# A change to a kernel

A Trainium2 kernel in Tile for eight cores. Each change is traced through the code before it is run; then its result is given, and at the end why.

## The inputs

From the reference program:

~~~python
kernel_name = 'mk_cond_seq_d1_seqx_r2_8215a7'
~~~

The reference program's inputs, by name, type and shape, before any split over the cores:

~~~text
x: bfloat16 [4, 1024, 512]
cond_1024: bfloat16 [4, 512]
L0_cond_g1: bfloat16 [1]
L0_cond_g2: bfloat16 [1]
L0_cond_gq: bfloat16 [1]
L0_cond_gk: bfloat16 [1]
L0_cond_Wqkv: bfloat16 [1536, 512]
L0_cond_bqkv: bfloat16 [1536]
L0_cond_Wproj: bfloat16 [512, 512]
L0_cond_bproj: bfloat16 [512]
L0_cond_Wfc1: bfloat16 [2048, 512]
L0_cond_bfc1: bfloat16 [2048]
L0_cond_Wfc2: bfloat16 [512, 2048]
L0_cond_bfc2: bfloat16 [512]
L0_cond_Wada: bfloat16 [3072, 512]
L0_cond_bada: bfloat16 [3072]
~~~

## The kernel

This version passes the check below.

~~~python
from contextlib import ExitStack
import concourse.bass as bass
import concourse.tile as tile
from concourse import mybir
from concourse.libnrt import (
    get_dma_mask_from_physical,
    logical_to_physical_core_id,
    PhysicalAddress,
)
from concourse.masks import make_identity
BF = mybir.dt.bfloat16
F32 = mybir.dt.float32
AF = mybir.ActivationFunctionType
ALU = mybir.AluOpType
I32 = mybir.dt.int32
ET = mybir.EngineType
D = 512
HD = 32
DM = 2048
T = 1024
CH = 256
NCH = 2
GROUPS = [list(range(8))]
def input_shard_spec() -> dict[str, tuple]:
    eight = ("core_a", "core_b", "hbm")
    return {"L0_cond_Wfc1": (eight, None), "L0_cond_Wfc2": (None, eight)}
def _bits(mask):
    return bin(mask).count("1")
def kernel(tc: tile.TileContext, ins: dict, outs: list) -> None:
    nc = tc.nc
    out = outs[0]
    x = ins["x"]
    cond = ins["cond_1024"]
    W = {k[len("L0_cond_"):]: v for k, v in ins.items() if k.startswith("L0_cond_")}
    pid = nc.partition_id()
    hh = pid % 2
    bb = pid // 2
    consts = tc.sbuf_pool(name="consts", bufs=1)
    sb = tc.sbuf_pool(name="sb", bufs=2)
    ps_sc = tc.psum_pool(name="ps_sc", bufs=2)
    ps_av = tc.psum_pool(name="ps_av", bufs=1)
    ps_m = tc.psum_pool(name="ps_m", bufs=2)
    with consts as cp, sb as sp, ps_sc as psc, ps_av as pav, ps_m as pm, nc.allow_low_precision(
        reason="bf16 storage"
    ):
        out_own = cp.tile([128, 4, D], BF, name="out_own")
        out_all = cp.tile([128, 8, 4, D], BF, name="out_all")
        w1T = cp.tile([128, 8, 4, 256], BF, name="w1T")
        w2T = cp.tile([128, 8, 2, D], BF, name="w2T")
        o_recv = [cp.tile([128, 2, CH], BF, name=f"o_recv{c}") for c in range(NCH)]
        o_send = [cp.tile([128, 2, CH], BF, name=f"o_send{c}") for c in range(NCH)]
        _body(tc, nc, locals())
def _body(tc, nc, env):
    g = dict(env)
    (cp, sp, psc, pav, pm) = (g["cp"], g["sp"], g["psc"], g["pav"], g["pm"])
    x, cond, W, out = g["x"], g["cond"], g["W"], g["out"]
    pid, hh, bb = g["pid"], g["hh"], g["bb"]
    w1T, w2T, o_recv, o_send, out_own, out_all = (
        g["w1T"], g["w2T"], g["o_recv"], g["o_send"], g["out_own"], g["out_all"])
    stack = ExitStack()
    stack2 = ExitStack()
    cc = stack.enter_context(tc.collective(
        replica_groups=GROUPS, shared_outs=[w1T[:], w2T[:]] + [t[:] for t in o_recv],
        sems=2 + NCH))
    w_sem, ex_sem = cc.sems[:2], cc.sems[2:2 + NCH]
    warm = cp.tile([128, 8], F32, name="warm")
    nc.vector.memset(warm[:], 0.0)
    nc.scalar.activation(warm[:], warm[:], AF.Tanh)
    c_r = cp.tile([4, 128], BF, name="c_r")
    nc.sync.dma_start(
        out=c_r[:], in_=cond[bass.ds(bb, 1), :].rearrange("o (t p) -> (o t) p", p=128))
    c_b = cp.tile([128, D], BF, name="c_b")
    vec = cp.tile([128, 128], BF, name="vec")
    nc.vector.memset(vec[:], 0.0)
    gsc = cp.tile([1, 4], BF, name="gsc")
    xv = x.rearrange("b (h t) d -> (b h) t d", h=2)
    xn = [cp.tile([128, 4, D], BF, name=f"xn{i}") for i in range(2)]
    for i in range(2):
        nc.sync.dma_start(
            out=xn[0][:, 2 * i:2 * i + 2, :],
            in_=xv[bass.ds(pid, 1), 256 * i:256 * i + 256].rearrange("o (n p) d -> p (o n) d", p=128))
        if i == 0:
            nc.sync.dma_start(out=c_b[:], in_=cond[bass.ds(bb, 1), :].broadcast_to([128, D]))
    wada = [cp.tile([128, 8, D], BF, name="wada0"), cp.tile([128, 16, D], BF, name="wada1")]
    wadv = W["Wada"].rearrange("(t p) d -> p t d", p=128)
    nc.scalar.dma_start(out=wada[0][:, 4:8, :], in_=wadv[:, 4:8, :])
    nc.scalar.dma_start(out=wada[0][:, 0:4, :], in_=wadv[:, 0:4, :])
    nc.sync.dma_start(
        out=xn[1][:],
        in_=xv[bass.ds(bb * 2 + 1 - hh, 1)].rearrange("o (n p) d -> p (o n) d", p=128))
    wq = cp.tile([128, 6, D], BF, name="wq")
    wqv = W["Wqkv"].rearrange("(s h t p) d -> s h p t d", s=3, h=2, p=128)
    R_BADA, R_BQ, R_BPROJ, R_B1, R_B2 = 16, 40, 44, 48, 64
    rowsv = lambda a: a.rearrange("(t p) -> t p", p=128)
    bqv = W["bqkv"].rearrange("(s h t p) -> s h t p", s=3, h=2, p=128)
    ident = cp.tile([128, 128], BF, name="ident")
    make_identity(nc, ident[:])
    nc.gpsimd.dma_start(out=vec[R_BADA:R_BADA + 24, :], in_=rowsv(W["bada"]))
    for i, k in enumerate(("g1", "g2", "gq", "gk")):
        nc.gpsimd.dma_start(out=gsc[0:1, i:i + 1], in_=W[k].rearrange("(o a) -> o a", o=1))
    nc.gpsimd.dma_start(out=vec[R_BPROJ:R_BPROJ + 4, :], in_=rowsv(W["bproj"]))
    nc.gpsimd.dma_start(out=vec[R_B1:R_B1 + 16, :], in_=rowsv(W["bfc1"]))
    nc.gpsimd.dma_start(out=vec[R_B2:R_B2 + 4, :], in_=rowsv(W["bfc2"]))
    for s in range(2):
        nc.scalar.dma_start(
            out=vec[R_BQ + 2 * s:R_BQ + 2 * s + 2, :],
            in_=bqv[s][bass.ds(hh, 1)].rearrange("o t p -> (o t) p"))
    for s in (1, 0, 2):
        nc.sync.dma_start(
            out=wq[:, 2 * s:2 * s + 2, :],
            in_=wqv[s][bass.ds(hh, 1)].rearrange("o p t d -> p (o t) d"))
    bv_b = cp.tile([128, 256], BF, name="bv_b")
    nc.scalar.dma_start(
        out=bv_b[:],
        in_=bqv[2][bass.ds(hh, 1)].rearrange("o t p -> o (t p)").broadcast_to([128, 256]))
    w1n = cp.tile([128, 2, D], BF, name="w1n")
    w2n = cp.tile([128, 4, 256], BF, name="w2n")
    nc.sync.dma_start(out=w1n[:], in_=W["Wfc1"].rearrange("(t p) d -> p t d", p=128))
    nc.sync.dma_start(out=w2n[:], in_=W["Wfc2"].rearrange("(t p) f -> p t f", p=128))
    nc.sync.dma_start(out=wada[1][:], in_=wadv[:, 8:24, :])
    wpn = cp.tile([128, 4, D], BF, name="wpn")
    wpv = W["Wproj"].rearrange("(t p) (h i) -> h p t i", p=128, h=2)
    nc.sync.dma_start(
        out=wpn[:, :, 0:256], in_=wpv[bass.ds(hh, 1)].rearrange("o p t i -> p (o t) i"))
    nc.sync.dma_start(
        out=wpn[:, :, 256:512], in_=wpv[bass.ds(1 - hh, 1)].rearrange("o p t i -> p (o t) i"))
    ones = cp.tile([128, 128], BF, name="ones")
    nc.vector.memset(ones[:], 1.0)
    blk = cp.tile([128, 4], BF, name="blk")
    nc.vector.memset(blk[:], 0.0)
    for r in range(4):
        nc.vector.memset(blk[32 * r:32 * r + 32, r:r + 1], 1.0)
    mhalf = cp.tile([128, 64], F32, name="mhalf")
    nc.vector.memset(mhalf[:], -0.5)
    wz = cp.tile([128, 512], BF, name="wz")
    nc.vector.memset(wz[:], 0.0)
    wps = pav.tile([128, 512], F32, name="wps", tag="po")
    for i in range(16):
        nc.tensor.matmul(wps[:], wz[:, 0:128], wz[:], start=True, stop=True)
    def big_ps(name, shape, dt):
        return psc.tile(shape, dt, name=name, tag="sc")
    def mis_ps(name, shape, dt):
        return pm.tile(shape, dt, name=name, tag="m")
    pc = mis_ps("pc", [128, 4], BF)
    nc.tensor.transpose(pc[:], c_r[:], ident[0:4, 0:4])
    cT = cp.tile([128, 4], F32, name="cT")
    nc.vector.tensor_copy(cT[:], pc[:])
    thT = cp.tile([128, 4], F32, name="thT")
    nc.scalar.activation(thT[:], cT[:], AF.Tanh, scale=0.5)
    nc.vector.tensor_scalar(thT[:], thT[:], 0.5, 0.5, ALU.mult, ALU.add)
    silT = cp.tile([128, 4], BF, name="silT")
    nc.vector.tensor_tensor(silT[:], thT[:], cT[:], ALU.mult)
    sil = cp.tile([128, D], F32, name="sil")
    nc.scalar.activation(sil[:], c_b[:], AF.Tanh, scale=0.5)
    nc.scalar.preload_act_table(AF.Sqrt)
    ada = cp.tile([128, 24], F32, name="ada")
    wadT = cp.tile([128, 2, 4, 512], BF, name="wadT", tag="hT")
    pada = pav.tile([128, 8], F32, name="pada", tag="psu")
    for hf in (1, 0):
        for d2 in range(2):
            pt = mis_ps("pt_wa", [128, 2, 512], BF)
            for e in range(2):
                for t in range(4):
                    dt = 2 * d2 + e
                    nc.tensor.transpose(
                        pt[:, e, t * 128:t * 128 + 128],
                        wada[0][:, 4 * hf + t, dt * 128:dt * 128 + 128], ident[:])
            if d2 == 0:
                nc.vector.tensor_copy(wadT[:, hf, 0:2, :], pt[:])
            else:
                nc.scalar.copy(wadT[:, hf, 2:4, :], pt[:])
        for t in range(4):
            for dt in range(4):
                nc.tensor.matmul(
                    pada[:, 4 * hf + t:4 * hf + t + 1], wadT[:, hf, dt, t * 128:t * 128 + 128],
                    silT[:, dt:dt + 1], start=dt == 0, stop=dt == 3)
    def ada_rows(js):
        for j in js:
            jk = sp.tile([128, D], BF, name="jk")
            nc.vector.scalar_tensor_tensor(
                jk[:], wada[1][:, j - 8, :], 1.0, sil[:], ALU.mult, ALU.mult,
                accum_out=ada[:, j:j + 1])
    ssx = cp.tile([128, 8], F32, name="ssx")
    rsx = cp.tile([128, 8], F32, name="rsx")
    dg = cp.tile([128, 8, 128], BF, name="dg")
    for h in range(2):
        sl = slice(4 * h, 4 * h + 4)
        for i in range(4 * h, 4 * h + 4):
            junk = sp.tile([128, D], BF, name="junk")
            xi = xn[i // 4][:, i % 4, :]
            if i % 4 == 3:
                nc.vector.scalar_tensor_tensor(
                    junk[:], xi, 1.0, xi, ALU.mult, ALU.mult, accum_out=ssx[:, i:i + 1])
            else:
                nc.scalar.activation(junk[:], xi, AF.Square, accum_out=ssx[:, i:i + 1])
        nc.scalar.activation(rsx[:, sl], ssx[:, sl], AF.Sqrt)
        nc.vector.tensor_scalar(rsx[:, sl], rsx[:, sl], 1e-12, None, ALU.max)
        nc.vector.reciprocal(rsx[:, sl], rsx[:, sl])
        for i in range(4 * h, 4 * h + 4):
            nc.vector.tensor_scalar(dg[:, i, :], ident[:], rsx[:, i:i + 1], None, ALU.mult)
    pv = mis_ps("pv", [128, 128], BF)
    nc.tensor.transpose(pv[:], vec[:], ident[:])
    vT = cp.tile([128, 128], F32, name="vT")
    nc.vector.tensor_copy(vT[:], pv[:])
    pg = mis_ps("pg", [128, 4], F32)
    nc.tensor.matmul(pg[:], ones[0:1, :], gsc[0:1, :], start=True, stop=True)
    gS = cp.tile([128, 4], F32, name="gS")
    nc.vector.tensor_copy(gS[:], pg[:])
    c_k = cp.tile([128, 1], F32, name="c_k")
    nc.vector.tensor_scalar(
        c_k[:], gS[:, 2:3], gS[:, 3:4], float(HD) ** 0.5, ALU.mult, ALU.mult)
    rD = float(D) ** 0.5
    sc1 = cp.tile([128, 4], F32, name="sc1")
    sc2 = cp.tile([128, 4], F32, name="sc2")
    def scales(s_t, off, gi):
        nc.vector.tensor_scalar(s_t[:], ada[:, off:off + 4], 1.0, rD, ALU.add, ALU.mult)
        nc.vector.tensor_scalar(s_t[:], s_t[:], gS[:, gi:gi + 1], None, ALU.mult)
    nc.vector.tensor_tensor(ada[:, 0:8], pada[:], vT[:, R_BADA:R_BADA + 8], ALU.add)
    scales(sc1, 4, 0)
    sh1 = ada[:, 0:4]
    wqT = cp.tile([128, 4, 768], BF, name="wqT")
    for dt in range(4):
        pt = mis_ps("pt_wq", [128, 768], BF)
        for j in (2, 3, 0, 1, 4, 5):
            nc.tensor.transpose(
                pt[:, 128 * j:128 * j + 128], wq[:, j, dt * 128:dt * 128 + 128], ident[:])
        if dt % 2 == 0:
            nc.vector.tensor_copy(wqT[:, dt, :], pt[:])
        else:
            nc.scalar.copy(wqT[:, dt, :], pt[:])
    hT = cp.tile([128, 4, T], BF, name="hT", tag="hT")
    for h in range(2):
        for d2 in range(2):
            if h == 0:
                pt = big_ps("pt_h", [128, 2, 512], F32)
                pts_ = [pt[:, 0], pt[:, 1]]
            elif d2 == 0:
                pts_ = [pav.tile([128, 512], F32, name="pt_h2", tag=t_)[:] for t_ in ("po", "psu")]
            else:
                pts_ = [mis_ps("pt_h3", [128, 512], F32)[:] for _ in range(2)]
            for e in range(2):
                dt = 2 * d2 + e
                for i in range(4):
                    nc.tensor.matmul(
                        pts_[e][:, i * 128:i * 128 + 128], xn[h][:, i, dt * 128:dt * 128 + 128],
                        dg[:, 4 * h + i, :], start=True, stop=True)
                if dt % 2 == 0:
                    nc.vector.tensor_scalar(
                        hT[:, dt, h * 512:h * 512 + 512], pts_[e], sc1[:, dt:dt + 1],
                        sh1[:, dt:dt + 1], ALU.mult, ALU.add)
                else:
                    nc.scalar.activation(
                        hT[:, dt, h * 512:h * 512 + 512], pts_[e], AF.Identity,
                        bias=sh1[:, dt:dt + 1], scale=sc1[:, dt:dt + 1])
    qkT = {}
    raw = {}
    sqs = {}
    pool_ins = []
    rnbs = {}
    v_sb = cp.tile([128, 8, 256], BF, name="v_sb")
    def rsqrt(dst, src, w):
        t = sp.tile([128, 64], F32, name="nt")[:, 0:w]
        nc.vector.tensor_scalar(
            t.bitcast(I32), src.bitcast(I32), 1, None, ALU.logical_shift_right)
        nc.vector.tensor_scalar(
            dst.bitcast(I32), t.bitcast(I32), -1, 0x5F3759DF, ALU.mult, ALU.add)
        for _ in range(3):
            nc.vector.tensor_tensor(t, dst, dst, ALU.mult)
            nc.vector.scalar_tensor_tensor(t, t, -0.5, src, ALU.mult, ALU.mult)
            nc.vector.scalar_tensor_tensor(dst, t, 1.5, dst, ALU.add, ALU.mult)
    def qk_mm(gr, s, h, mk):
        if h == 0:
            raw[s, gr] = cp.tile([128, T], BF, name=f"raw{s}{gr}", tag=f"raw{s}")
        pq = mk("pq", [128, 512], F32)
        for dt in range(4):
            nc.tensor.matmul(
                pq[:], wqT[:, dt, 256 * s + 128 * gr:256 * s + 128 * gr + 128],
                hT[:, dt, h * 512:h * 512 + 512], start=dt == 0, stop=dt == 3)
        bcol = vT[:, R_BQ + 2 * s + gr:R_BQ + 2 * s + gr + 1]
        sq = sp.tile([128, 512], BF, name="sq", bufs=4)
        rsl = raw[s, gr][:, h * 512:h * 512 + 512]
        if gr == 0:
            nc.scalar.activation(sq[:], pq[:], AF.Square, bias=bcol)
        nc.vector.tensor_scalar(rsl, pq[:], bcol, None, ALU.add)
        if gr == 1:
            pool_ins.append(nc.gpsimd.tensor_tensor(sq[:], rsl, rsl, ALU.mult))
        sqs[s, gr, h] = sq
    def qk_ss(gr):
        pss = mis_ps("pss", [128, 2, 8, 4], F32)
        for s in (1, 0):
            for i in range(8):
                nc.tensor.matmul(
                    pss[:, s, i, :], sqs[s, gr, i // 4][:, (i % 4) * 128:(i % 4) * 128 + 128],
                    blk[:], start=True, stop=True)
        ssq = cp.tile([128, 64], F32, name="ssq", tag="ssq")
        rn = cp.tile([128, 64], F32, name="rn", tag="rn")
        pssf = pss[:].rearrange("p s a b -> p (s a b)")
        if gr == 0:
            nc.scalar.activation(rn[:], pssf, AF.Sqrt)
            nc.vector.tensor_scalar(rn[:], rn[:], 1e-12, None, ALU.max)
            nc.vector.reciprocal(rn[:], rn[:])
        else:
            nc.vector.tensor_scalar(ssq[:], pssf, 1e-24, None, ALU.max)
            rsqrt(rn[:], ssq[:], 64)
        rnb = cp.tile([128, 2, 8, 4, HD], BF, name=f"rnb{gr}", tag="rnb")
        for s in (1, 0):
            dst = rnb[:, s].rearrange("p a b e -> p (a b) e")
            src = rn[:, 32 * s:32 * s + 32].unsqueeze(2).broadcast_to([128, 32, HD])
            if gr == 0 and s == 0:
                nc.scalar.copy(dst, src)
            else:
                nc.vector.tensor_copy(dst, src)
        rnbs[gr] = rnb
        for s in (0, 1):
            qkT[s, gr] = cp.tile([128, T], BF, name=f"qkT{s}{gr}")
    def qk_norm(gr, s, part, mk):
        tiles = [4 * part + i for i in range(4)] if s == 1 else [
            2 * part, 2 * part + 1, 4 + 2 * part, 5 + 2 * part]
        pb = mk("pb", [128, 2, 256], F32)
        for i, t in enumerate(tiles):
            nc.tensor.matmul(
                pb[:, i // 2, (i % 2) * 128:(i % 2) * 128 + 128],
                rnbs[gr][:, s, t].rearrange("p a e -> p (a e)"), ident[:], start=True, stop=True)
        view = lambda a: (
            a[:, part * 512:part * 512 + 512].rearrange("p (s t) -> p s t", s=2) if s == 1 else
            a[:].rearrange("p (s t) -> p s t", s=2)[:, :, part * CH:(part + 1) * CH])
        rsl, osl = view(raw[s, gr]), view(qkT[s, gr])
        if s == 1:
            return nc.vector.scalar_tensor_tensor(osl, rsl, c_k[:], pb[:], ALU.mult, ALU.mult)
        return nc.vector.tensor_tensor(osl, rsl, pb[:], ALU.mult)
    def v_part(i):
        pvv = mis_ps("pvv", [128, 2, 256], F32)
        for u in range(2):
            kt = 2 * i + u
            for dt in range(4):
                nc.tensor.matmul(
                    pvv[:, u, :], hT[:, dt, kt * 128:kt * 128 + 128], wqT[:, dt, 512:768],
                    start=dt == 0, stop=dt == 3 and i > 0)
            if i < 1:
                nc.tensor.matmul(
                    pvv[:, u, :], ones[0:1, :], bv_b[0:1, :], start=False, stop=True)
        if i < 1:
            nc.scalar.copy(v_sb[:, 2 * i:2 * i + 2, :], pvv[:])
        else:
            nc.vector.tensor_tensor(
                v_sb[:, 2 * i:2 * i + 2, :], pvv[:],
                bv_b[:].unsqueeze(1).broadcast_to([128, 2, 256]), ALU.add)
    incs = []
    def share(i):
        pt = mis_ps("pt_ws", [128, 1024], BF)
        for e in range(8):
            src = (w1n[:, e % 2, (e // 2) * 128:(e // 2) * 128 + 128] if i == 0 else
                   w2n[:, e % 4, (e // 4) * 128:(e // 4) * 128 + 128])
            nc.tensor.transpose(pt[:, e * 128:e * 128 + 128], src, ident[:])
        ws = cp.tile([128, 1024], BF, name=f"ws{i}")
        nc.vector.tensor_copy(ws[:], pt[:])
        dst = (w1T, w2T)[i]
        incs.append(cc.remote_dma_broadcast_einops(
            dst[:].rearrange("p r a b -> p r (a b)"), ws[:],
            remote_sem=w_sem[i], repeat="R p f -> S p R f"))
    pts = {}
    acc = {}
    oos = {}
    def scores(n):
        c, gr, kt = n // 16, n // 8 % 2, n % 8
        qT = qkT[0, gr][:].rearrange("p (s t) -> p s t", s=2)[:, :, c * CH:(c + 1) * CH]
        kT = qkT[1, gr]
        scs = []
        for u in range(2):
            sc = big_ps("sc", [128, 2, 2, CH], F32)
            for w in range(2):
                r = 2 * u + w
                nc.tensor.matmul(
                    sc[:, w], kT[32 * r:32 * r + 32, kt * 128:kt * 128 + 128],
                    qT[32 * r:32 * r + 32], start=True, stop=True)
            scs.append(sc)
        return scs
    def av(n):
        c, gr, kt = n // 16, n // 8 % 2, n % 8
        if kt == 0:
            acc[0] = pav.tile([128, 2, CH], F32, name="po")
            acc[1] = pav.tile([128, 2, CH], F32, name="psu")
        po, psu = acc[0], acc[1]
        for r in range(4):
            nc.tensor.matmul(
                po[32 * r:32 * r + 32], v_sb[:, kt, gr * 128 + 32 * r:gr * 128 + 32 * r + 32],
                pts[n, r // 2][:, r % 2], start=kt == 0, stop=kt == 7,
                tile_position=(0, 32 * r))
        for r in range(4):
            nc.tensor.matmul(
                psu[32 * r:32 * r + 32], ones[:, 0:32],
                pts[n, r // 2][:, r % 2], start=kt == 0, stop=kt == 7,
                tile_position=(0, 32 * r))
        if kt == 7:
            rs = sp.tile([128, 2, CH], F32, name="rs")
            nc.scalar.activation(rs[:], psu[:], AF.Ln)
            nc.scalar.activation(rs[:], rs[:], AF.Exp, scale=-1.0)
            nc.vector.tensor_tensor(o_send[c][:, gr, :], po[:, 1, :], rs[:, 1, :], ALU.mult)
            oo = cp.tile([128, CH], BF, name=f"oo{c}{gr}")
            nc.vector.tensor_tensor(oo[:], po[:, 0, :], rs[:, 0, :], ALU.mult)
            oos[c, gr] = oo
    def step(n):
        if n < 32:
            scs = scores(n)
            for u in range(2):
                pts[n, u] = sp.tile([128, 2, 2, CH], BF, name="pt", bufs=6)
            nc.scalar.activation(pts[n, 0][:], scs[0][:], AF.Exp)
        if n > 0:
            av(n - 1)
        if n < 32:
            nc.scalar.activation(pts[n, 1][:], scs[1][:], AF.Exp)
    def send(c):
        for arm in tc.SwitchCoreId([mybir.EngineType.Pool], n=128):
            pa_ = PhysicalAddress.from_phys(int(arm) ^ 1)
            mask = get_dma_mask_from_physical(int(arm), int(arm) ^ 1)
            cc.remote_dma(
                o_recv[c][:], o_send[c][:], remote_sem=ex_sem[c], pid=pa_.pnc,
                routing_id=pa_.rid, dma_engine_mask=mask)
    def recv(c):
        cc.wait_inc(ex_sem[c], 16, acquire=[o_recv[c][:]])
    gb1 = cp.tile([128, 4], F32, name="gb1")
    gb2 = cp.tile([128, 4], F32, name="gb2")
    gm2b = cp.tile([128, D], F32, name="gm2b")
    sh2 = ada[:, 12:16]
    gm1 = ada[:, 8:12]
    gm2 = ada[:, 20:24]
    def ada_bias(a, b):
        nc.vector.tensor_tensor(ada[:, a:b], ada[:, a:b], vT[:, R_BADA + a:R_BADA + b], ALU.add)
    def late_ada():
        ada_bias(12, 24)
        scales(sc2, 16, 1)
        nc.vector.tensor_tensor(gb2[:], gm2, vT[:, R_B2:R_B2 + 4], ALU.mult)
        gmb = cp.tile([128, 4], BF, name="gmb")
        nc.vector.tensor_copy(gmb[:], gm2)
        pb = mis_ps("pgm", [128, D], F32)
        for t in range(4):
            nc.tensor.matmul(
                pb[:, t * 128:t * 128 + 128], gmb[:, t:t + 1].broadcast_to([128, 128]), ident[:],
                start=True, stop=True)
        nc.vector.tensor_copy(gm2b[:], pb[:])
    wpT = cp.tile([128, 4, D], BF, name="wpT", tag="wq")
    xTb = cp.tile([128, 4, 512], BF, name="xTb", tag="xn1")
    def wp_part(it):
        pt = mis_ps("pt_wp", [128, 2, 512], BF)
        for e in range(2):
            for o in range(4):
                nc.tensor.transpose(
                    pt[:, e, o * 128:o * 128 + 128],
                    wpn[:, o, (2 * it + e) * 128:(2 * it + e) * 128 + 128], ident[:])
        return nc.vector.tensor_copy(wpT[:, 2 * it:2 * it + 2, :], pt[:])
    def x_part(dt):
        pt = mis_ps("pt_x", [128, 512], BF)
        for i in range(4):
            nc.tensor.transpose(
                pt[:, i * 128:i * 128 + 128], xn[0][:, i, dt * 128:dt * 128 + 128], ident[:])
        return nc.vector.tensor_scalar(xTb[:, dt, :], pt[:], gb1[:, dt:dt + 1], None, ALU.add)
    x2s, h2s, gls, us = {}, {}, {}, {}
    def proj(c, o, mk):
        rhs = [oos[c, 0][:], oos[c, 1][:], o_recv[c][:, 0, :], o_recv[c][:, 1, :]]
        if o == 0:
            x2s[c] = cp.tile([128, 4, CH], BF, name=f"x2{c}")
            x2s[c, 1] = cp.tile([128, 4, CH], BF, name=f"sq2{c}", tag="sq2")
        x2, sq2 = x2s[c], x2s[c, 1]
        pp = mk("pp", [128, CH], F32)
        for i in range(4):
            nc.tensor.matmul(
                pp[:], wpT[:, i, o * 128:o * 128 + 128], rhs[i], start=i == 0, stop=i == 3)
        nc.vector.scalar_tensor_tensor(
            x2[:, o, :], pp[:], gm1[:, o:o + 1], xTb[:, o, c * CH:c * CH + CH],
            ALU.mult, ALU.add)
        if c == 0:
            nc.gpsimd.tensor_tensor(sq2[:, o, :], x2[:, o, :], x2[:, o, :], ALU.mult)
        else:
            nc.scalar.activation(sq2[:, o, :], x2[:, o, :], AF.Square)
    rn2b = {}
    def norm2a(c, mk):
        sq2 = x2s[c, 1]
        p2 = mk("p2", [128, 2], F32)
        for i in range(2):
            for dt in range(4):
                nc.tensor.matmul(
                    p2[:, i:i + 1], sq2[:, dt, i * 128:i * 128 + 128], ones[:, 0:1],
                    start=dt == 0, stop=dt == 3)
        ss2 = cp.tile([128, 2], F32, name=f"ss2{c}")
        nc.vector.tensor_scalar(ss2[:], p2[:], 1e-24, None, ALU.max)
        rn2 = cp.tile([128, 2], F32, name=f"rn2{c}")
        rsqrt(rn2[:], ss2[:], 2)
        rn2b[c] = cp.tile([128, 2], BF, name=f"rn2b{c}")
        nc.vector.tensor_copy(rn2b[c][:], rn2[:])
    def norm2b(c, mk):
        x2 = x2s[c]
        pb2 = mk("pb2", [128, CH], F32)
        for i in range(2):
            nc.tensor.matmul(
                pb2[:, i * 128:i * 128 + 128], rn2b[c][:, i:i + 1].broadcast_to([128, 128]),
                ident[:], start=True, stop=True)
        h2 = cp.tile([128, 4, CH], BF, name=f"h2{c}", tag="h2")
        h2s[c] = h2
        for dt in range(4):
            nc.vector.scalar_tensor_tensor(
                h2[:, dt, :], x2[:, dt, :], sc2[:, dt:dt + 1], pb2[:], ALU.mult, ALU.mult)
            nc.vector.tensor_scalar(h2[:, dt, :], h2[:, dt, :], sh2[:, dt:dt + 1], None, ALU.add)
        for dt in range(4):
            nc.gpsimd.tensor_scalar(x2[:, dt, :], x2[:, dt, :], gb2[:, dt:dt + 1], None, ALU.add)
        if c == 0:
            ugl = cp.tile([128, 2, 16, CH], BF, name=f"ugl{c}", tag="wada1")
            us[c], gls[c] = ugl[:, 0], ugl[:, 1]
        else:
            gls[c] = cp.tile([128, 16, CH], BF, name=f"gl{c}", tag="wada0")[:]
    def fc1(c, f2, mk):
        pf = mk("pf", [128, 2, CH], F32)
        for f in (2 * f2, 2 * f2 + 1):
            for dt in range(4):
                nc.tensor.matmul(
                    pf[:, f % 2, :], w1T[:, f // 2, dt, (f % 2) * 128:(f % 2) * 128 + 128],
                    h2s[c][:, dt, :], start=dt == 0, stop=dt == 3)
            if c == 1:
                nc.scalar.activation(
                    gls[c][:, f, :], pf[:, f % 2, :], AF.Gelu_apprx_tanh,
                    bias=vT[:, R_B1 + f:R_B1 + f + 1])
        if c == 0:
            f = 2 * f2
            nc.vector.tensor_tensor(
                us[c][:, f:f + 2, :], pf[:],
                vT[:, R_B1 + f:R_B1 + f + 2].unsqueeze(2).broadcast_to([128, 2, CH]), ALU.add)
    def gelu(c):
        for q in range(4):
            nc.scalar.activation(
                gls[c][:, 4 * q:4 * q + 4, :], us[c][:, 4 * q:4 * q + 4, :], AF.Gelu_apprx_tanh)
    def fc2(c, i, mk):
        px = mis_ps("px", [128, D], BF)
        for dt in range(4):
            nc.tensor.transpose(
                px[:, dt * 128:dt * 128 + 128], x2s[c][:, dt, i * 128:i * 128 + 128], ident[:])
        pz = mk("pz", [128, D], F32)
        for f in range(16):
            nc.tensor.matmul(
                pz[:], gls[c][:, f, i * 128:i * 128 + 128], w2T[:, f // 2, f % 2, :],
                start=f == 0, stop=f == 15)
        zg = sp.tile([128, D], F32, name="zg")
        nc.vector.tensor_tensor(zg[:], pz[:], gm2b[:], ALU.mult)
        nc.vector.tensor_tensor(out_own[:, 2 * c + i, :], zg[:], px[:], ALU.add)
    outv = out.rearrange("b (h n p) d -> p (b h) n d", h=2, p=128)
    def gather(c, t0, nt, cc):
        out_sem = cc.sems
        sl = slice(t0, t0 + nt)
        for arm in tc.SwitchCoreId([mybir.EngineType.Pool], n=512):
            rank = arm.logical % 8
            me = int(arm) % 128
            dst = logical_to_physical_core_id(arm.logical - rank, arm.node_id_4)
            if rank:
                pa_ = PhysicalAddress.from_phys(dst, node_id=arm.node_id_4)
                cc.remote_dma(
                    out_all[:, rank, sl, :], out_own[:, sl, :], remote_sem=out_sem[c],
                    pid=pa_.pnc, routing_id=pa_.rid,
                    dma_engine_mask=get_dma_mask_from_physical(me, dst))
            else:
                n = sum(
                    _bits(get_dma_mask_from_physical(
                        logical_to_physical_core_id(arm.logical + r, arm.node_id_4), me))
                    for r in range(1, 8))
                cc.wait_inc(out_sem[c], n, acquire=[out_all[:]])
        nc.sync.dma_start(out=outv[:, 0, sl, :], in_=out_own[:, sl, :])
        for t in range(t0, t0 + nt):
            for i in range(2):
                rr = slice(1 + 4 * i, 5 + 3 * i)
                eng = nc.sync if c == 0 else (nc.sync, nc.scalar)[i]
                eng.dma_start(out=outv[:, rr, t, :], in_=out_all[:, rr, t, :])
    def memsets():
        with tc.issue_after(pool_ins[-1].ins):
            for r in range(1, 8):
                nc.gpsimd.memset(out_all[:, r], 0.0)
    def fill_gen():
        v_part(1)
        yield 1.05
        for s_ in (1, 0):
            for h in range(2):
                qk_mm(1, s_, h, mis_ps)
                yield 1.05
            if s_ == 1:
                v_part(2)
                yield 1.05
        qk_ss(1)
        yield 0.4
        v_part(3)
        yield 1.05
        for a, b in ((0, 0), (1, 0), (1, 1), (0, 1)):
            last = qk_norm(1, a, b, mis_ps)
            yield 0.27
        share(0)
        yield 0.55
        share(1)
        yield 0.55
        memsets()
        with tc.issue_after(last.ins):
            nc.vector.tensor_scalar(sil[:], sil[:], 0.5, 0.5, ALU.mult, ALU.add)
            nc.vector.tensor_tensor(sil[:], sil[:], c_b[:], ALU.mult)
            ada_rows(range(8, 12))
            ada_bias(8, 12)
            nc.vector.tensor_tensor(gb1[:], gm1, vT[:, R_BPROJ:R_BPROJ + 4], ALU.mult)
        for k in range(6):
            ins_ = wp_part(k) if k < 2 else x_part(k - 2)
            with tc.issue_after(ins_.ins):
                ada_rows((12 + 2 * k, 13 + 2 * k))
            yield 0.55 if k < 2 else 0.28
        late_ada()
        yield 0.3
        yield None
        for o in range(4):
            proj(0, o, mis_ps)
            yield 0.53
        yield 0.3
        norm2a(0, mis_ps)
        yield 0.3
        yield 0.7
        norm2b(0, mis_ps)
        yield 0.8
        yield 0.8
        for f2 in range(8):
            fc1(0, f2, mis_ps)
            yield 1.05
        yield None
    fg = fill_gen()
    credit = [0.0]
    def fill(us_):
        credit[0] += us_
        while credit[0] > 0:
            d = next(fg)
            if d is None:
                return False
            credit[0] -= d
        return True
    man = stack2.enter_context(tc.manual_schedule(engines={ET.PE, ET.Activation}))
    for s_ in (1, 0):
        for h in range(2):
            qk_mm(0, s_, h, (big_ps, mis_ps)[h])
    qk_ss(0)
    nc.scalar.preload_act_table_set("natural_log_exp_and_others")
    v_part(0)
    qk_norm(0, 0, 0, big_ps)
    qk_norm(0, 1, 0, big_ps)
    qk_norm(0, 1, 1, mis_ps)
    qk_norm(0, 0, 1, mis_ps)
    open_ = True
    for n in range(18):
        step(n)
        if open_:
            open_ = fill(1.25 if n < 8 else 0.7)
    while open_:
        open_ = fill(1.0)
    send(0)
    recv(0)
    for i, t in enumerate((w1T, w2T)):
        cc.wait_inc(w_sem[i], incs[i], acquire=[t[:]])
    credit[0] = 0.0
    open_ = True
    for n in range(18, 33):
        step(n)
        if n >= 20 and open_:
            open_ = fill(1.0)
    while open_:
        open_ = fill(1.0)
    send(1)
    gelu(0)
    fc2(0, 0, mis_ps)
    recv(1)
    for o in range(4):
        proj(1, o, big_ps)
    norm2a(1, big_ps)
    fc2(0, 1, mis_ps)
    norm2b(1, big_ps)
    stack.close()
    with tc.collective(replica_groups=GROUPS, shared_outs=[out_all[:]], sems=3) as cc2:
        cc2.wait_entry_barrier(synchronizes=[out_all[:]])
        gather(0, 0, 2, cc2)
        for f2 in range(8):
            fc1(1, f2, big_ps)
        fc2(1, 0, mis_ps)
        gather(1, 2, 1, cc2)
        fc2(1, 1, mis_ps)
        gather(2, 3, 1, cc2)
        stack2.close()
~~~

## The check

Each version is built for the chip and then run in the instruction-level simulator with its race detector on. The run must end, and the outputs must be finite and agree with the reference within bounds. A version can fail by a data race, a semaphore race, a deadlock, NaN or inf, wrong values, a read of memory that it has not written, or a refusal by the build. The simulator fills memory that was never written with NaN and refuses most reads of bytes that still belong to an earlier tile. Tile gives a tile its slot at its first write; tiles of one tag take their slots in the order in which the code first writes them, while other ready work may be reordered; a deadlock over slots is found when the kernel is built.

## Change 1, to the kernel above

~~~diff
--- before.py
+++ after.py
@@ -59,6 +59,7 @@
         g["w1T"], g["w2T"], g["o_recv"], g["o_send"], g["out_own"], g["out_all"])
     stack = ExitStack()
     stack2 = ExitStack()
+    stack2.enter_context(tc.manual_schedule(engines={ET.PE, ET.Activation}))
     cc = stack.enter_context(tc.collective(
         replica_groups=GROUPS, shared_outs=[w1T[:], w2T[:]] + [t[:] for t in o_recv],
         sems=2 + NCH))
@@ -135,7 +136,7 @@
     wz = cp.tile([128, 512], BF, name="wz")
     nc.vector.memset(wz[:], 0.0)
     wps = pav.tile([128, 512], F32, name="wps", tag="po")
-    for i in range(16):
+    for i in range(9):
         nc.tensor.matmul(wps[:], wz[:, 0:128], wz[:], start=True, stop=True)
     def big_ps(name, shape, dt):
         return psc.tile(shape, dt, name=name, tag="sc")
@@ -165,10 +166,7 @@
                     nc.tensor.transpose(
                         pt[:, e, t * 128:t * 128 + 128],
                         wada[0][:, 4 * hf + t, dt * 128:dt * 128 + 128], ident[:])
-            if d2 == 0:
-                nc.vector.tensor_copy(wadT[:, hf, 0:2, :], pt[:])
-            else:
-                nc.scalar.copy(wadT[:, hf, 2:4, :], pt[:])
+            nc.vector.tensor_copy(wadT[:, hf, 2 * d2:2 * d2 + 2, :], pt[:])
         for t in range(4):
             for dt in range(4):
                 nc.tensor.matmul(
@@ -188,7 +186,7 @@
         for i in range(4 * h, 4 * h + 4):
             junk = sp.tile([128, D], BF, name="junk")
             xi = xn[i // 4][:, i % 4, :]
-            if i % 4 == 3:
+            if i % 4 >= 2:
                 nc.vector.scalar_tensor_tensor(
                     junk[:], xi, 1.0, xi, ALU.mult, ALU.mult, accum_out=ssx[:, i:i + 1])
             else:
@@ -218,6 +216,9 @@
     nc.vector.tensor_tensor(ada[:, 0:8], pada[:], vT[:, R_BADA:R_BADA + 8], ALU.add)
     scales(sc1, 4, 0)
     sh1 = ada[:, 0:4]
+    wps = big_ps("wps2", [128, 512], F32)
+    for i in range(9):
+        nc.tensor.matmul(wps[:], wz[:, 0:128], wz[:], start=True, stop=True)
     wqT = cp.tile([128, 4, 768], BF, name="wqT")
     for dt in range(4):
         pt = mis_ps("pt_wq", [128, 768], BF)
@@ -353,11 +354,12 @@
                    w2n[:, e % 4, (e // 4) * 128:(e // 4) * 128 + 128])
             nc.tensor.transpose(pt[:, e * 128:e * 128 + 128], src, ident[:])
         ws = cp.tile([128, 1024], BF, name=f"ws{i}")
-        nc.vector.tensor_copy(ws[:], pt[:])
+        ins_ = nc.vector.tensor_copy(ws[:], pt[:])
         dst = (w1T, w2T)[i]
         incs.append(cc.remote_dma_broadcast_einops(
             dst[:].rearrange("p r a b -> p r (a b)"), ws[:],
             remote_sem=w_sem[i], repeat="R p f -> S p R f"))
+        return ins_
     pts = {}
     acc = {}
     oos = {}
@@ -453,7 +455,7 @@
         for i in range(4):
             nc.tensor.transpose(
                 pt[:, i * 128:i * 128 + 128], xn[0][:, i, dt * 128:dt * 128 + 128], ident[:])
-        return nc.vector.tensor_scalar(xTb[:, dt, :], pt[:], gb1[:, dt:dt + 1], None, ALU.add)
+        return nc.vector.tensor_copy(xTb[:, dt, :], pt[:])
     x2s, h2s, gls, us = {}, {}, {}, {}
     def proj(c, o, mk):
         rhs = [oos[c, 0][:], oos[c, 1][:], o_recv[c][:, 0, :], o_recv[c][:, 1, :]]
@@ -484,7 +486,7 @@
         ss2 = cp.tile([128, 2], F32, name=f"ss2{c}")
         nc.vector.tensor_scalar(ss2[:], p2[:], 1e-24, None, ALU.max)
         rn2 = cp.tile([128, 2], F32, name=f"rn2{c}")
-        rsqrt(rn2[:], ss2[:], 2)
+        nc.gpsimd.tensor_tensor(rn2[:], ss2[:], mhalf[:, 0:2], ALU.pow)
         rn2b[c] = cp.tile([128, 2], BF, name=f"rn2b{c}")
         nc.vector.tensor_copy(rn2b[c][:], rn2[:])
     def norm2b(c, mk):
@@ -570,96 +572,67 @@
         with tc.issue_after(pool_ins[-1].ins):
             for r in range(1, 8):
                 nc.gpsimd.memset(out_all[:, r], 0.0)
-    def fill_gen():
-        v_part(1)
-        yield 1.05
-        for s_ in (1, 0):
-            for h in range(2):
-                qk_mm(1, s_, h, mis_ps)
-                yield 1.05
-            if s_ == 1:
-                v_part(2)
-                yield 1.05
-        qk_ss(1)
-        yield 0.4
-        v_part(3)
-        yield 1.05
-        for a, b in ((0, 0), (1, 0), (1, 1), (0, 1)):
+    def rows(after, js):
+        with tc.issue_after(after.ins):
+            ada_rows(js)
+    def norms1():
+        for a, b in ((1, 0), (0, 0), (1, 1), (0, 1)):
             last = qk_norm(1, a, b, mis_ps)
-            yield 0.27
-        share(0)
-        yield 0.55
-        share(1)
-        yield 0.55
         memsets()
         with tc.issue_after(last.ins):
             nc.vector.tensor_scalar(sil[:], sil[:], 0.5, 0.5, ALU.mult, ALU.add)
             nc.vector.tensor_tensor(sil[:], sil[:], c_b[:], ALU.mult)
-            ada_rows(range(8, 12))
-            ada_bias(8, 12)
-            nc.vector.tensor_tensor(gb1[:], gm1, vT[:, R_BPROJ:R_BPROJ + 4], ALU.mult)
-        for k in range(6):
-            ins_ = wp_part(k) if k < 2 else x_part(k - 2)
-            with tc.issue_after(ins_.ins):
-                ada_rows((12 + 2 * k, 13 + 2 * k))
-            yield 0.55 if k < 2 else 0.28
-        late_ada()
-        yield 0.3
-        yield None
-        for o in range(4):
-            proj(0, o, mis_ps)
-            yield 0.53
-        yield 0.3
-        norm2a(0, mis_ps)
-        yield 0.3
-        yield 0.7
-        norm2b(0, mis_ps)
-        yield 0.8
-        yield 0.8
-        for f2 in range(8):
-            fc1(0, f2, mis_ps)
-            yield 1.05
-        yield None
-    fg = fill_gen()
-    credit = [0.0]
-    def fill(us_):
-        credit[0] += us_
-        while credit[0] > 0:
-            d = next(fg)
-            if d is None:
-                return False
-            credit[0] -= d
-        return True
-    man = stack2.enter_context(tc.manual_schedule(engines={ET.PE, ET.Activation}))
+    def late_gate():
+        ada_bias(8, 12)
+        nc.vector.tensor_tensor(gb1[:], gm1, vT[:, R_BPROJ:R_BPROJ + 4], ALU.mult)
+        for dt in range(4):
+            nc.gpsimd.tensor_scalar(xTb[:, dt, :], xTb[:, dt, :], gb1[:, dt:dt + 1], None, ALU.add)
+    sched = {
+        0: [lambda: v_part(1)],
+        1: [lambda: qk_mm(1, 1, 0, mis_ps)],
+        2: [lambda: qk_mm(1, 1, 1, mis_ps)],
+        3: [lambda: qk_mm(1, 0, 0, mis_ps)],
+        4: [lambda: qk_mm(1, 0, 1, mis_ps), lambda: v_part(2)],
+        5: [lambda: qk_ss(1)],
+        6: [lambda: v_part(3)],
+        7: [norms1],
+        8: [lambda: rows(share(0), (8, 9))],
+        9: [lambda: rows(share(1), (10, 11))],
+        10: [lambda: rows(wp_part(0), (12, 13))],
+        11: [lambda: rows(wp_part(1), (14, 15))],
+        12: [lambda: rows(x_part(0), (16, 17))],
+        13: [lambda: rows(x_part(1), (18, 19))],
+        14: [lambda: rows(x_part(2), (20, 21))],
+        15: [lambda: rows(x_part(3), (22, 23))],
+        16: [late_gate, late_ada],
+        20: [lambda: proj(0, 0, mis_ps), lambda: proj(0, 1, mis_ps)],
+        21: [lambda: proj(0, 2, mis_ps), lambda: proj(0, 3, mis_ps)],
+        22: [lambda: norm2a(0, mis_ps)],
+        23: [lambda: norm2b(0, mis_ps)],
+    }
+    for f2 in range(8):
+        sched[25 + f2] = [lambda f2=f2: fc1(0, f2, mis_ps)]
+    def steps(a, b):
+        for n in range(a, b):
+            step(n)
+            for fn in sched.get(n, []):
+                fn()
     for s_ in (1, 0):
         for h in range(2):
             qk_mm(0, s_, h, (big_ps, mis_ps)[h])
     qk_ss(0)
     nc.scalar.preload_act_table_set("natural_log_exp_and_others")
     v_part(0)
+    qk_norm(0, 1, 0, big_ps)
     qk_norm(0, 0, 0, big_ps)
-    qk_norm(0, 1, 0, big_ps)
     qk_norm(0, 1, 1, mis_ps)
     qk_norm(0, 0, 1, mis_ps)
-    open_ = True
-    for n in range(18):
-        step(n)
-        if open_:
-            open_ = fill(1.25 if n < 8 else 0.7)
-    while open_:
-        open_ = fill(1.0)
+    steps(0, 18)
     send(0)
     recv(0)
     for i, t in enumerate((w1T, w2T)):
         cc.wait_inc(w_sem[i], incs[i], acquire=[t[:]])
-    credit[0] = 0.0
-    open_ = True
-    for n in range(18, 33):
-        step(n)
-        if n >= 20 and open_:
-            open_ = fill(1.0)
-    while open_:
-        open_ = fill(1.0)
+    steps(18, 33)
     send(1)
     gelu(0)
     fc2(0, 0, mis_ps)
~~~

### Trace

1. Hunks, in order.
 - `stack2.enter_context(tc.manual_schedule(...))` moves to the top of `_body`: PE and ACT follow code order from the start.
 - Warm-up matmuls on `wps` (tag "po") drop from 16 to 9.
 - `wadT` copies go all to DVE, slice `2 * d2:2 * d2 + 2`.
 - `junk`/`ssx`: DVE takes i%4 of 2 and 3.
 - New `wps2` from `big_ps` (tag "sc"), nine matmuls.
 - `share` returns the `ws` copy.
 - `x_part` only copies; the `gb1` add moves to GpSimd in `late_gate`.
 - `norm2a(0/1)` replaces `rsqrt` by a GpSimd `pow` with `mhalf`.
 - `fill_gen`/`fill`/`credit` give way to `sched`, `steps`, `rows`, `norms1`, `late_gate`; the order of (s, part) norms changes.

2. Manual order. Can PE or ACT wait, in code order, for something later in the code? PE goes `wps`, `pc`, `pt_wa`/`pada`, `pv`, `pg`, `wps2`, `pt_wq`, hT matmuls. Their inputs (`c_r`, `ident`, `wada[0]`, `silT`, `vec`, `gsc`, `wq`, `xn`, `dg`) are all written by lines above. ACT goes `warm` Tanh, its DMAs, `thT`, `sil`, Square, Sqrt, `wqT` copies, Identity. `vec[R_BQ..]` waits for a DVE memset above it. No edge points backwards, so code order is a valid order. The old `man = ...` line is removed, so the context is entered once; `stack2.close()` still ends it inside `cc2`.

3. PSUM slots. "sc": two slots of 4 KiB (two banks each), "m": two of one bank, "po" and "psu": one each; 4+2+2 = 8 banks, unchanged by `wps2` (2 KiB in a 4 KiB slot). Could a tile hold its slot past the next taker? `wps2` has no reader and is released after its ninth matmul; `pt_h` for d2=0 takes the other slot, d2=1 takes the one freed by `wps2`. `pt_h2` takes "po" after `wps` and "psu" after `pada`, whose reader `ada[:, 0:8], pada[:]` is above. `pt_h3` takes "m" after `pt_wq`, read by its copies. Closed. `wz` is memset before both uses, and every `wps2` matmul has `start=True`; nothing reads the result.

4. `wadT`: d2=0 writes 0:2, d2=1 writes 2:4, for hf 1 and 0. The old slices are covered exactly. DVE reads a bf16 PSUM bank and writes SBUF; legal. `hT` shares tag "hT" and is first written after the `pada` matmuls.

5. `junk`, two slots: i=0 and 1 on ACT, 2 and 3 on DVE, 4 and 5 on ACT, 6 and 7 on DVE. ACT's Sqrt for h=0 waits for DVE's columns 2 and 3; DVE i=2 waits for the slot of ACT i=0. ACT i=4 comes after that Sqrt and needs the slot of i=2. No cycle. All eight `ssx` columns are written.

6. Attention order, by hand. Before the loop: `v_part(0)` gives kt 0,1; all four gr=0 norms are done. n=0: `step(0)`, then `v_part(1)` gives kt 2,3. `step(2)` runs `av(1)`, `step(3)` runs `av(2)`. At n=4, `v_part(2)` gives kt 4,5 before `step(5)` runs `av(4)`. At n=6, `v_part(3)` gives kt 6,7 before `step(7)` runs `av(6)`. At n=7 `norms1` writes all of `qkT[*,1]` before `step(8)` calls `scores(8)` with gr=1. Each is met with no trip to spare, but met.

7. The gr=1 inputs: `qk_mm(1,1,0)`, `(1,1,1)`, `(1,0,0)`, `(1,0,1)` at n=1 to 4 create `raw[1,1]` at h=0 first, then `raw[0,1]`. The tags `raw1`/`raw0` hold gr=0 data last read by norms before the loop. `sq` has four slots; the four gr=0 tiles were read in `qk_ss(0)`. `qk_ss(1)` at n=5 has all four `sqs`; `rnb` was last read by gr=0 norms. `pool_ins[-1]` exists when `memsets()` runs at n=7.

8. `rows`: does an ada column read `sil` early, or get missed? `sil` is finished in `norms1` at n=7. Columns: (8,9) at n=8, (10,11), (12,13), (14,15), (16,17), (18,19), (20,21), (22,23) at n=15: all of 8 to 23. `late_gate` then runs `ada_bias(8, 12)` and `late_ada` runs `ada_bias(12, 24)`; each column is biased once. `share` now returns an instruction and `.ins` is taken as from `wp_part`. `issue_after` edges run from an earlier DVE copy to later DVE work, so no cycle. `wada1` is last read at n=15; `ugl` on its slot is first written at n=25.

9. `xTb`: `x_part(0..3)` at n=12 to 15 writes all four dt; xn1's old contents were last read by the hT matmuls. `late_gate` adds `gb1` in place on GpSimd, SBUF only, bf16 with an fp32 `[128,1]` scalar, the form `norm2b` already has for `gb2`. Is the gated value what `proj` reads? `proj(0, 0)` is at n=20, after n=16 in code, and Tile tracks the tile's write-then-read. Sum: x + gb1 rounded once to bf16, the copy of x being exact; same value.

10. `pow`: operands `ss2`, `mhalf[:, 0:2]`, `rn2`, all fp32 `[128, 2]` in SBUF. The Trainium skill's PSUM page bars GpSimd from PSUM; `p2` is still read by DVE into `ss2`, so that bar is not met. `mhalf` is memset to -0.5 in full. `ss2` is at least 1e-24, so the result is finite, at most 1e12, and equals the reciprocal root. Whether GpSimd's tensor_tensor takes `ALU.pow` is not stated in the Trainium skill; this stays a small open risk. The GPSIMD page warns that consecutive Pool instructions are not a barrier across cores: here every Pool instruction reads the same partitions it or DVE wrote, and Tile places waits.

11. Pool and remote waits. Can a blocking wait on Pool precede work that its peer needs? `share(0)` and `share(1)` come at n=8 and 9, before `send(0)`, `recv(0)` and the `w_sem` waits; `incs` has two entries by then. The `late_gate` adds are needed only by `proj(0)` and `proj(1)`, both after `recv(0)` in code; neither `send(0)` nor its `o_send[0]` (last half written in `av(15)`, step 16) needs them. `send(1)` needs `av(31)`, which on PE comes after `pb2`, hence after the `pow` of c=0; so that `pow` is ordered before it by data. The `pow` of c=1 follows `recv(1)` by data. No closed loop. Semaphore counts are untouched; one `share` per `w_sem`.

12. The second half: n=20, 21 `proj(0, 0..3)`; n=22 `norm2a`; n=23 `norm2b`; n=25 to 32 `fc1(0, 0..7)`, and `steps(18, 33)` includes 32, so `us[0]` is complete before `gelu(0)`. `w1T` is acquired before step 18. `oos[0,1]` is written in step 16. The `f2=f2` default binds each trip. "m" tiles in each function are read within it, so the two slots turn over.

13. Weighing. Every read has its write earlier in code and no slot is held across its next taker. The riskiest new access is PE's tight order of `v_sb` and `qkT[*,1]` against `av`/`scores`, closed by `sched.get(n, [])` running before `step(n + 1)` and `av(n - 1)` lagging a trip. The residual doubts are the legality of `pow` on GpSimd and the wider manual region. The forecast is a pass.

Verdict before the run: it passes the check (chance of passing: 86 in 100).

### Result

The version passed the check.

## Why change 1 passed

A near version read memory that it had not written, or went out of bounds:

~~~text
concourse.bass_interp.WorkerFailure: Worker process crashed during simulation: 8 (exit code 1)
Worker 8 raised RuntimeError: Attempt to read data for sbuf tensor xTb_429 (id: 62) accessed memory that's potentially conflicting with
- xn1_139 (line 78, id: 20)
~~~

From that version to this one:

~~~diff
--- before.py
+++ after.py
@@ -599,5 +599,5 @@
         8: [lambda: rows(share(0), (8, 9))],
         9: [lambda: rows(share(1), (10, 11))],
-        10: [lambda: rows(wp_part(0), (12, 13)), late_gate],
+        10: [lambda: rows(wp_part(0), (12, 13))],
         11: [lambda: rows(wp_part(1), (14, 15))],
         12: [lambda: rows(x_part(0), (16, 17))],
@@ -605,5 +605,5 @@
         14: [lambda: rows(x_part(2), (20, 21))],
         15: [lambda: rows(x_part(3), (22, 23))],
-        16: [late_ada],
+        16: [late_gate, late_ada],
         20: [lambda: proj(0, 0, mis_ps), lambda: proj(0, 1, mis_ps)],
         21: [lambda: proj(0, 2, mis_ps), lambda: proj(0, 3, mis_ps)],
~~~

The fragile place is the gate that this change splits off. `x_part` now only copies into `xTb`, and `late_gate` adds `gb1` in place: `xTb[:, dt, :]` is both input and output. `xTb` has tag "xn1", the slot of the old `xn1` tile. The in-place add is therefore right only if all four `x_part` copies come before it in code.

In the passing version `12:` to `15:` of `sched` run `x_part(0)` to `x_part(3)`, and `16: [late_gate, late_ada]` runs the add after them. `proj(0, 0, mis_ps)` at 20 comes later still. Tile orders the writer before the reader from code order.

The near version put `late_gate` in entry 10, two trips before `x_part(0)`. Its first add read `xTb` while no line had written it, so the bytes were still those of the earlier tile. The message names that pair: a read of `xTb_429` conflicting with `xn1_139`. Had it run on, the later copies would have overwritten the gated values; not run. `ada` columns 8 to 11 are filled at 8 and 9, so `ada_bias(8, 12)` was not the fault.

The deciding rule is the check's: most reads of bytes that still belong to an earlier tile are refused, and the in-place add's read is one of them.

The trace in hindsight. The forecast was right. Step 9 decided it: it lists the `x_part` writes at n=12 to 15 and `late_gate` at n=16, and adds the last reader of xn1's old contents.

Step 6 is false in "Each is met with no trip to spare": `v_part(1)` runs at n=0 and kt=2 is first used by `av(2)` in `step(3)`, so it has two trips to spare. The other three, at n=4, 6 and 7, have none.

Step 13 ranked `v_sb` and `qkT` as the riskiest access; the near run failed at `xTb`, which step 9 had closed.

The pass settles that the build and simulator accept `pow` on GpSimd and the wider manual region. It does not settle `pow` on a chip.

To carry over. When a fused write is split into a plain copy and a later in-place update on a tile that reuses another tile's tag, check that every copy stands before the update in the unrolled code order, entry by entry of the schedule.
